# A change to a kernel

A Trainium2 kernel in raw Bass. Each change is traced through the code before it is run; then its result is given, and at the end why.

## The reference

~~~python
import numpy as np
import jax
import jax.numpy as jnp
def _softmax(x, axis=-1):
    return jax.nn.softmax(x, axis=axis)
def _gelu(x):
    return jax.nn.gelu(x, approximate=True)
def _silu(x):
    return jax.nn.silu(x)
def _sigmoid(x):
    return jax.nn.sigmoid(x)
def _layernorm(x, axis=-1, eps=1e-05):
    m = jnp.mean(x, axis=axis, keepdims=True)
    v = jnp.var(x, axis=axis, keepdims=True)
    return (x - m) / jnp.sqrt(v + eps)
def _scatter_add(tgt, idx, src, axis=0):
    return tgt.at[idx].add(src)
def _segment_sum(src, seg, n):
    return jax.ops.segment_sum(src, seg, n)
kernel_name = 'mk_seq_postln_d1_jaxref_r4_0c7530'
def setup_inputs(seed: int=0):
    np.random.seed(seed)
    _w = jnp.asarray
    def _L0_attn_setup():
        import jax, jax.numpy as jnp
        import numpy as np
        B, T, D = (1, 1024, 256)
        H, KD, VD = (16, 64, 64)
        MIN_THETA, MAX_THETA = (1.0, 10000.0)
        def _sin_cos(t, d, dtype):
            half = d // 2
            p = jnp.arange(half, dtype=dtype) / (half - 1)
            thetas = MIN_THETA * (MAX_THETA / MIN_THETA) ** p
            pos = jnp.arange(t, dtype=dtype)[:, None] / thetas[None, :]
            return (jnp.sin(pos), jnp.cos(pos))
        def _rope(x, sin, cos):
            d = x.shape[-1] // 2
            x_hi, x_lo = (x[..., :d], x[..., d:])
            y_lo = x_lo * cos + x_hi * sin
            y_hi = x_hi * cos - x_lo * sin
            return jnp.concatenate([y_lo, y_hi], axis=-1)
        key = jax.random.key(seed)
        k0, k1, k2 = jax.random.split(key, 3)
        x = jax.random.normal(k0, (B, T, D), dtype=jnp.float32)
        W_in = jax.random.normal(k1, ((2 * KD + VD) * H, D), dtype=jnp.float32) * 0.02
        b_in = jnp.zeros(((2 * KD + VD) * H,), dtype=jnp.float32)
        W_out = jax.random.normal(k2, (D, H * VD), dtype=jnp.float32) * 0.02
        b_out = jnp.zeros((D,), dtype=jnp.float32)
        return {'x': x, 'W_in': W_in, 'b_in': b_in, 'W_out': W_out, 'b_out': b_out}
    _L0_attn_in = _L0_attn_setup()
    def _L0_ffn_setup():
        import jax, jax.numpy as jnp
        import numpy as np
        N_EXPERTS = 16
        TOP_K = int(N_EXPERTS * 0.2)
        EPS = 1e-12
        key = jax.random.key(seed)
        ks = jax.random.split(key, 6)
        B, T, D, H, E = (4, 256, 256, 512, N_EXPERTS)
        x = jax.random.normal(ks[0], (B, T, D), dtype=jnp.float32)
        gate = jax.random.normal(ks[1], (D, E), dtype=jnp.float32)
        W1 = jax.random.normal(ks[2], (E, D, H), dtype=jnp.float32) * (1.0 / np.sqrt(D))
        b1 = jax.random.normal(ks[3], (E, H), dtype=jnp.float32) * 0.02
        W2 = jax.random.normal(ks[4], (E, H, D), dtype=jnp.float32) * (1.0 / np.sqrt(H))
        b2 = jax.random.normal(ks[5], (E, D), dtype=jnp.float32) * 0.02
        return {'x': x, 'gate': gate, 'W1': W1, 'b1': b1, 'W2': W2, 'b2': b2}
    _L0_ffn_in = _L0_ffn_setup()
    _d = {'L0_attn_x': _L0_attn_in['x'], 'L0_attn_W_in': _L0_attn_in['W_in'], 'L0_attn_b_in': _L0_attn_in['b_in'], 'L0_attn_W_out': _L0_attn_in['W_out'], 'L0_attn_b_out': _L0_attn_in['b_out'], 'L0_ffn_gate': _L0_ffn_in['gate'], 'L0_ffn_W1': _L0_ffn_in['W1'], 'L0_ffn_b1': _L0_ffn_in['b1'], 'L0_ffn_W2': _L0_ffn_in['W2'], 'L0_ffn_b2': _L0_ffn_in['b2']}
    _x0 = _d['L0_attn_x']
    _d['L0_attn_x'] = jax.random.normal(jax.random.fold_in(jax.random.key(seed), 1), (4, 1024, 256), dtype=_x0.dtype)
    del _x0
    return _d
def reference(L0_attn_x, L0_attn_W_in, L0_attn_b_in, L0_attn_W_out, L0_attn_b_out, L0_ffn_gate, L0_ffn_W1, L0_ffn_b1, L0_ffn_W2, L0_ffn_b2):
    def _L0_attn_ref(x, W_in, b_in, W_out, b_out):
        import jax, jax.numpy as jnp
        import numpy as np
        B, T, D = (1, 1024, 256)
        H, KD, VD = (16, 64, 64)
        MIN_THETA, MAX_THETA = (1.0, 10000.0)
        def _sin_cos(t, d, dtype):
            half = d // 2
            p = jnp.arange(half, dtype=dtype) / (half - 1)
            thetas = MIN_THETA * (MAX_THETA / MIN_THETA) ** p
            pos = jnp.arange(t, dtype=dtype)[:, None] / thetas[None, :]
            return (jnp.sin(pos), jnp.cos(pos))
        def _rope(x, sin, cos):
            d = x.shape[-1] // 2
            x_hi, x_lo = (x[..., :d], x[..., d:])
            y_lo = x_lo * cos + x_hi * sin
            y_hi = x_hi * cos - x_lo * sin
            return jnp.concatenate([y_lo, y_hi], axis=-1)
        b, t, _ = x.shape
        proj = x @ W_in.T + b_in
        i1, i2 = (KD * H, 2 * KD * H)
        q = proj[..., :i1].reshape(b, t, H, KD).transpose(0, 2, 1, 3)
        k = proj[..., i1:i2].reshape(b, t, H, KD).transpose(0, 2, 1, 3)
        v = proj[..., i2:].reshape(b, t, H, VD).transpose(0, 2, 1, 3)
        sin, cos = _sin_cos(t, KD, x.dtype)
        q = _rope(q, sin, cos)
        k = _rope(k, sin, cos)
        scale = 1.0 / np.sqrt(KD)
        att = jnp.einsum('bhqd,bhkd->bhqk', q, k) * jnp.asarray(scale, x.dtype)
        mask = jnp.tril(jnp.ones((t, t), dtype=bool))
        att = jnp.where(mask[None, None], att, jnp.asarray(-jnp.inf, x.dtype))
        att = jax.nn.softmax(att, axis=-1)
        y = jnp.einsum('bhqk,bhkd->bhqd', att, v)
        y = y.transpose(0, 2, 1, 3).reshape(b, t, H * VD)
        return y @ W_out.T + b_out
    def _L0_ffn_ref(x, gate, W1, b1, W2, b2):
        import jax, jax.numpy as jnp
        import numpy as np
        N_EXPERTS = 16
        TOP_K = int(N_EXPERTS * 0.2)
        EPS = 1e-12
        raw_gate = jax.nn.softmax(jnp.einsum('btd,de->bte', x, gate), axis=-1)
        _, topk_idx = jax.lax.top_k(raw_gate, TOP_K)
        mask = jax.nn.one_hot(topk_idx, raw_gate.shape[-1], dtype=raw_gate.dtype).sum(axis=2)
        gate_topk = mask * raw_gate
        gate_topk = gate_topk / jnp.maximum(jnp.sum(jnp.abs(gate_topk), axis=-1, keepdims=True), EPS)
        hidden = jax.nn.relu(jnp.einsum('btd,edh->bteh', x, W1) + b1)
        expert_out = jnp.einsum('bteh,ehd->bted', hidden, W2) + b2
        return jnp.einsum('bte,bted->btd', gate_topk, expert_out)
    x = L0_attn_x
    x = _layernorm(x + _L0_attn_ref(x, L0_attn_W_in, L0_attn_b_in, L0_attn_W_out, L0_attn_b_out), axis=-1)
    x = _layernorm(x + _L0_ffn_ref(x, L0_ffn_gate, L0_ffn_W1, L0_ffn_b1, L0_ffn_W2, L0_ffn_b2), axis=-1)
    return x
_drawn_inputs = setup_inputs
def setup_inputs(seed=0):
    import zlib
    import numpy as np
    out = dict(_drawn_inputs(seed))
    spreads = {'L0_attn_b_in': (0.0, 0.1), 'L0_attn_b_out': (0.0, 0.1)}
    factors = {'L0_ffn_b1': 5.124, 'L0_ffn_b2': 3.541}
    for name, (base, spread) in spreads.items():
        noise = np.random.default_rng([zlib.crc32(name.encode()), seed]).standard_normal(out[name].shape)
        drawn = base * np.exp(spread * noise) if base else spread * noise
        out[name] = jnp.asarray(drawn.astype(out[name].dtype))
    for name, factor in factors.items():
        out[name] = (out[name] * factor).astype(out[name].dtype)
    return out
~~~

## The kernel

This version passes the check below. Parts that the changes do not touch are left out, as marked.

~~~python
from contextlib import ExitStack
import numpy as np
import concourse.bass as bass
from concourse import mybir
ALU = mybir.AluOpType
ACT = mybir.ActivationFunctionType
AX_X = mybir.AxisListType.X
F32 = mybir.dt.float32
F32R = mybir.dt.float32r
BF16 = mybir.dt.bfloat16
I32 = mybir.dt.int32
U32 = mybir.dt.uint32
P = 128
B, T, D = 4, 1024, 256
H, HD = 16, 64
HALF = HD // 2
NTOK = B * T
TILES = NTOK // P
TB = T // P
DK = D // P
PAIRS = H // 2
STEPS = B * PAIRS
MASKED = -1.0e30
EPS = 1e-5
def parse(text):
    return [(w.rstrip("+-"), w.count("+") - w.count("-")) for w in text.split()]
PE_ORDER = parse("""B0.0 A0.0+ B0.1 A0.1+ A1.0+ B1.0 A1.1+ A2.0+ B1.1 X1 B2.0 A2.1+ A3.0+ B2.1 F0++ B3.0 A3.1+ D1- V8- V9- V10-
# ... lines 28 to 30 left out
ACT_ORDER = parse("""E0.0 E0.1 E1.0 E1.1 E2.0 w1 E2.1 E3.0 d1- h0++ N1- E3.1 E4.0 E4.1 h1++ E5.0 d0 h2++ E5.1 E6.0 N0 E6.1 E7.0
w0+ E8.0 E7.1 h3++ E8.1 E9.0 E9.1 E10.0 v2++ E10.1 E11.0 E11.1 v3++""")
DVE_ORDER = parse("""M11.1 M0.0+ C0 M0.1+ M1.0+ M1.1+ M2.0+ k0 M2.1+ M3.0+ k1 k2 r0++ M3.1+ R4- r1++ R5- M4.1+ k3 M4.0+ R6- R7-
M5.0+ r2++ G1- r3++ M5.1+ o1- M6.0+ R0 M6.1+ R1 M7.0+ R2 R3 G0 M7.1+ o2- M8.0+ M8.1+ M9.0+ o3- M9.1+ M10.0+
o0 M10.1+ M11.0+""")
POOL_ORDER = parse("""K11- T0 T1 T2 a0++ l0++ T3 a1++ l1++ a2++ l2++ K5 a3++ K6 l3++ K7 T8 T9 K8 T10 K9 T11 K10""")
SP_ORDER = parse("""L1+ S3+ L0++ W0++ S0++ W1++ S1++ S2++""")
UNITS = 12
ON_DIAGONAL = (0, 1, 2, 3, 8, 9, 10, 11)
P_PLACE = (1536, 2560, 3328, 3840, 0, 1024, 2048, 3072, 4096, 0, 768, 1280)
P_SIZE = 5120
D_SUMS, P_SUMS = 4, 7
MISC = [(e, ahead) for e, ahead in PE_ORDER if e[0] in "XOD"]
def both(event):
    return [event + ".0", event + ".1"] if event[0] in "AB" else [event]
PE_ORDER = [(e, ahead) for event, ahead in PE_ORDER for e in ([event] if "." in event else both(event))]
def wait_for(engine, semaphore, value, n):
    if not (isinstance(n, int) and n < 0):
        engine.wait_ge(semaphore, value)
def index_of(event):
    return int(event[1:].split(".")[0])
def key_unit(k):
    half, j = (0, k) if k < 4 else (1, k - 4)
    return half, j, 512 - 128 * max(j - 4 * half, 0)
def query_unit(u):
    if u < 4:
        return u, 0, (u + 1) * P, True
    blk = 4 + (u - 4) // 2
    return (blk, 0, 512, False) if u % 2 == 0 else (blk, 512, (blk + 1) * P - 512, True)
def misc_before(event, turn):
    i = [e for e, _ in MISC].index(event)
    while True:
        i -= 1
        e, ahead = MISC[i % len(MISC)]
        n = turn + i // len(MISC) + ahead
        if not isinstance(turn, int) or 0 <= n < STEPS:
            return e, n
        if i < -3 * len(MISC):
            return None
def attention_phase(nc, A, dram, shared):
# ... lines 71 to 74 left out
    with ExitStack() as ctx:
        def sb(name, shape, dt):
            return ctx.enter_context(nc.sbuf_tensor(name, shape, dt))
        def sem(name):
            return ctx.enter_context(nc.semaphore(name))
# ... lines 80 to 108 left out
        b_ps = ctx.enter_context(nc.psum_tensor("b_ps", [P, 2, 512], F32))
        a_ps = ctx.enter_context(nc.psum_tensor("a_ps", [P, 2, 512], F32))
        y_ps = ctx.enter_context(nc.psum_tensor("y_ps", [P, 512], F32))
        g_ps = ctx.enter_context(nc.psum_tensor("g_ps", [P, 2, 512], F32))
        t_ps = ctx.enter_context(nc.psum_tensor("t_ps", [P, 512], F32))
# ... lines 114 to 131 left out
        def flat(t):
            return t[:].rearrange("p a k c -> p (a k c)").bitcast(F32)
# ... lines 134 to 137 left out
        def x_raw(b, t):
            if b < 2:
                return x1[:, b * TB + t, :]
            if b == 2:
                return (yT, inv)[t // 4][:].rearrange("p a (i d) -> p (a i) d", d=D)[:, t % 4, :]
            return v_sb[:, 0].rearrange("p t s c -> p t (s c)")[:, t, :]
        W_UNITS = [("qk", p) for p in range(PAIRS)] + [("v", c) for c in range(PAIRS // 2)]
        X_UNITS = [(b, k, c) for b in range(B) for k in range(DK) for c in range(2)]
        WO_UNITS = [(r, c) for r in range(2) for c in range(2)]
        NW, NX = len(W_UNITS), len(X_UNITS)
        EARLY = NW + NX // B
# ... lines 149 to 161 left out
        def setup_places(u):
            if u < NW:
                return w_place[u][:, 0], w_place[u][:, 1]
            b, k, c = X_UNITS[u - NW]
            return [x_place[b][a][k][:, 512 * c:512 * c + 512] for a in range(2)]
        late_banks = [b_ps[:, i, :] for i in range(2)] + [a_ps[:, i, :] for i in range(2)]
        early_banks = late_banks + [g_ps[:, i, :] for i in range(2)]
        def setup_bank(u):
            if u < EARLY:
                return early_banks[u % 6]
            return late_banks[(u - EARLY) % 4]
        def turns(engine, turn, order):
            for it in range(-2, 5):
                turn(it, it % 4, order)
            with engine.Fori(0, STEPS // 4 - 2) as four:
                for i in (5, 6, 7, 8):
                    turn(four * 4 + i, i % 4, order)
            for it in range(STEPS - 3, STEPS + 1):
                turn(it, it % 4, order)
        def probs(k):
            w = key_unit(k)[2]
            return prob[:, P_PLACE[k]:P_PLACE[k] + 2 * w].rearrange("p (h w) -> p h w", h=2)
        block = ctx.enter_context(nc.Block())
        @block.sync
        def _(sp):
# ... lines 187 to 236 left out
            for b in range(1, B):
                sp.wait_ge(xsp[b], 64)
            def part(rows, c):
                return rows[..., 512 * c:512 * c + 512]
            def put_halves(n, s, c):
                sp.wait_ge(m["hi_done"], 4 * n + 2 * c + 2)
                sp.wait_ge(m["lo_done"], 4 * n + 2 * c + 2)
                if n >= 2:
                    sp.wait_ge(qk_ld[c][s], 64 * (n // 2))
                    sp.wait_ge(qk2_ld[c][s], 32 * (n // 2))
                for a, t in enumerate((hi, lo)):
                    sp.dma_start(part(hilo[s, a], c), part(t[:], c).bitcast(F32)).then_inc(hl_st[c], 16)
            def stack(n, s, c, second):
                sp.wait_ge(hl_st[c], 32 * (n + 1))
                for h in range(2):
                    wait_for(sp, b_fill[h], UNITS * (n - 2) + (8, UNITS)[c], n - 2)
                q_hi, k_hi, q_lo, k_lo = (part(hilo[s, a, 64 * i:64 * i + 64].rearrange("(h p) f c -> (p f) h c", h=2), c)
                                          for a in range(2) for i in range(2))
                if second:
                    for dst, src in ((q2[s][0:64, c], q_lo), (part(k2[s][0:64], c), k_hi)):
                        sp.dma_start(dst.bitcast(F32), src).then_inc(qk2_ld[c][s], 16)
                else:
                    for dst, src in ((q1[s][0:64], q_hi), (q1[s][64:P], q_hi), (k1[s][0:64], k_hi), (k1[s][64:P], k_lo)):
                        sp.dma_start(part(dst, c).bitcast(F32), src).then_inc(qk_ld[c][s], 16)
            def row(table, i):
                if isinstance(i, int):
                    return table[i]
                return table[bass.ds(i, 1)].rearrange("a p c -> (a p) c")
            def load_x(batch, c):
                sp.dma_start(xT[:, :, :, 512 * c:512 * c + 512].bitcast(F32),
                             row(xsplit, batch).rearrange("p (a k c) -> p a k c", a=2, k=DK)
                             [:, :, :, 512 * c:512 * c + 512]).then_inc(x_ld[c], 16)
            def turn(it, place):
                for e, ahead in SP_ORDER:
                    n, s, c = it + ahead, (place + ahead) % 2, index_of(e)
                    if not 0 <= n < STEPS:
                        continue
                    kind, more = e[0], (place + ahead) % PAIRS == PAIRS - 1 and n + 1 < STEPS
                    if kind == "W":
                        put_halves(n, s, c)
# ... lines 277 to 291 left out
            def store_x(it, b):
                sp.wait_ge(m["o_done"], 4 * it)
                sp.dma_start(row(xacc, b).rearrange("p (t d) -> p t d", d=D),
                             x1[:, b % 2 * TB:b % 2 * TB + TB, :] if isinstance(b, int) else
                             x1[:, bass.ds(b % 2 * TB, TB), :]).then_inc(m["x_st"], 16)
            def next_x(b):
                sp.wait_ge(m["x_st"], 16 * (b + 1))
                sp.dma_start(x1[:, b % 2 * TB:b % 2 * TB + TB, :], xv[b + 2]).then_inc(m["x_back"], 16)
# ... lines 300 to 323 left out
        def _(pool):
# ... lines 325 to 338 left out
            def turn(it, phase, order):
                for e, ahead in order:
                    n, s = it + ahead, (phase + ahead) % 2
                    if isinstance(n, int) and not 0 <= n < STEPS:
                        continue
                    kind, q = e[0], index_of(e)
                    half, cs = q % 2, slice(512 * (q // 2), 512 * (q // 2) + 512)
                    if kind == "a":
                        pool.wait_ge(m["rope_read"], 4 * n + q + 1)
                        if not (isinstance(n, int) and 4 * n + q == 0):
                            pool.wait_ge(m["hi_done"], 4 * n + q)
                            pool.wait_ge(m["lo_done"], 4 * n + q)
# ... lines 351 to 379 left out
        def _(pe):
            pe.wait_ge(m["consts"], 7)
            def transposes(u, blocks):
                if EARLY > u >= 6 or u >= EARLY + 4:
                    old = u - (6 if u < EARLY else 4)
                    pe.wait_ge(m["setup_hi"], old + 1)
                    pe.wait_ge(m["setup_lo"], old + 1)
                for i, block_ in enumerate(blocks):
                    ins = nc.tensor.transpose(setup_bank(u)[:, i * P:(i + 1) * P], block_, ident[:])
                ins.then_inc(m["setup_tr"], 1)
            def x_transposes(first, end):
                for u in range(first, end):
                    b, k, c = X_UNITS[u]
                    pe.wait_ge(x_in[b], 32 if b == 2 else 16)
                    transposes(NW + u, [x_raw(b, 4 * c + i)[:, k * P:(k + 1) * P] for i in range(4)])
            def late_transposes():
                x_transposes(EARLY - NW, NX)
                pe.wait_ge(m["wo_in"], 16)
                for i, (r, c) in enumerate(WO_UNITS):
                    transposes(NW + NX + i, [wo_raw[:, r, (4 * c + j) * P:(4 * c + j + 1) * P] for j in range(4)])
                pe.wait_ge(m["setup_lo"], NW + NX)
                pe.wait_ge(m["wo_ev"], len(WO_UNITS))
# ... lines 402 to 410 left out
            PRODUCTS = [(a, b, k) for a, b in ((0, 0), (0, 1), (1, 0)) for k in range(DK)]
# ... lines 412 to 424 left out
            def query_scores(s, h, u):
                blk, k0, w, diagonal = query_unit(u)
                out = a_ps[:, h, 0:w]
                ins = nc.tensor.matmul(out, q1[s][:, h, blk * P:(blk + 1) * P], k1[s][:, h, k0:k0 + w], start=True,
                                       stop=not diagonal, skip_group_check=True)
                if diagonal:
                    ins = nc.tensor.matmul(out[:, w - P:w], identb[:], maskb[:], start=False, stop=True,
                                           skip_group_check=True)
                ins.then_inc(a_fill[h], 1)
            def key_scores(s, h, k):
                half, j, w = key_unit(k)
                out, js, qs = b_ps[:, h, 0:w], slice(j * P, j * P + P), slice(512 * half + 512 - w, 512 * half + 512)
                nc.tensor.matmul(out, k1[s][:, h, js], q1[s][:, h, qs], start=True, stop=False, skip_group_check=True)
                ins = nc.tensor.matmul(out, k2[s][0:65, h, js], q2[s][0:65, half, h, 512 - w:512], start=False, stop=True,
                                       skip_group_check=True)
                ins.then_inc(b_fill[h], 1)
            def wait_misc(event, turn):
                old = misc_before(event, turn)
                if old:
                    e, n = old
                    i = index_of(e)
                    if e[0] == "X":
                        pe.wait_ge(m_row[i], n + 1)
                    elif e[0] == "O":
                        pe.wait_ge(m["o_done"], 4 * n + i + 1)
                    else:
                        pe.wait_ge(m["d_taken"], 2 * n + i + 1)
            def turn(it, phase, order):
                for e, ahead in order:
                    n, s, pairs = it + ahead, (phase + ahead) % 2, (phase + ahead) // 2 % 2
                    if isinstance(n, int) and not 0 <= n < STEPS:
                        continue
                    kind, q = e[0], index_of(e)
# ... lines 458 to 465 left out
                    elif kind == "B":
                        h = int(e[-1])
                        if q == 0:
                            if isinstance(n, int) and n == 0:
                                pe.wait_ge(m["ones_row"], 2)
                        if q in (0, 4):
# ... lines 472 to 476 left out
                    elif kind == "F":
                        first = isinstance(n, int) and n < 2
                        if q == 0:
                            wait_for(pe, m["v_taken"], 2 * n, n - 1)
                            if not first:
                                pe.wait_ge(w_ld[s], 16 * (n // 2 + 1))
                        else:
                            pe.wait_ge(m["rope_read"], 4 * n + (2 if q == 1 else 4))
                        if q < 2 and not first:
                            pe.wait_ge(x_ld[q], 16 * (n // PAIRS + 1))
                        if q == 2 and s == 0 and not first:
                            pe.wait_ge(m["wv_ld"], 16 * (n // 2 + 1))
                        proj_fill(s, q)
                        if isinstance(n, int) and n == 0 and q == 1:
                            late_transposes()
                    elif kind == "V":
# ... lines 493 to 534 left out
        def _(act):
            def high_halves(first, end):
                for u in range(first, end):
                    act.wait_ge(m["setup_tr"], u + 1)
                    if u >= NW and X_UNITS[u - NW] == (3, 0, 0):
                        act.wait_ge(m["wsp"], 16 * NW)
                    src = setup_bank(u)
                    if u < NW:
                        src = src.rearrange("p (k c) -> p k c", k=DK)
                    nc.scalar.activation(setup_places(u)[0], src, ACT.Copy).then_inc(m["setup_hi"], 1)
            def finish_high_halves():
                high_halves(EARLY, NW + NX)
                for i, (r, c) in enumerate(WO_UNITS):
                    act.wait_ge(m["setup_tr"], NW + NX + i + 1)
                    nc.scalar.activation(woT[:, 4 * c:4 * c + 4, r * P:(r + 1) * P],
                                         setup_bank(NW + NX + i).rearrange("p (j c) -> p j c", j=4),
                                         ACT.Copy).then_inc(m["wo_ev"], 1)
                for b in range(1, B):
                    act.wait_ge(xsp[b], 64)
            high_halves(0, EARLY)
            def turn(it, phase, order):
                for e, ahead in order:
                    n, s, pairs = it + ahead, (phase + ahead) % 2, (phase + ahead) // 2 % 2
                    if isinstance(n, int) and not 0 <= n < STEPS:
                        continue
                    kind, q = e[0], index_of(e)
# ... lines 561 to 578 left out
                    elif kind == "w":
                        act.wait_ge(m["turned"], 2 * n + q + 1)
                        wait_for(act, m_ld[q], 16 * n, n - 1)
                        nc.scalar.activation(mrow[q][:], t_ps[0:8, 0:P], ACT.Copy).then_inc(m_row[q], 1)
                        act.wait_ge(m_row[q], n + 1)
                        act.dma_start(q2[s][64:65, q].rearrange("a h (i q) -> a (h i) q", q=P).bitcast(F32), mrow[q][:].bitcast(F32))\
                            .then_inc(m_ld[q], 16)
                    elif kind == "h":
# ... lines 587 to 589 left out
                        nc.scalar.activation(hi[:, q % 2, 512 * (q // 2):512 * (q // 2) + 512], roped[:],
                                             ACT.Copy).then_inc(m["hi_done"], 1)
                        if isinstance(n, int) and n == 0 and q == 1:
                            finish_high_halves()
                    elif kind == "v":
# ... lines 595 to 598 left out
                        nc.scalar.activation(v_sb[:, pairs, t:t + 2].rearrange("p t s c -> p (t s c)"), g_ps[:, q - 2, :],
                                             ACT.Copy).then_inc(m["v_taken"], 1)
                    elif kind == "N":
                        act.wait_ge(m["pv_done"], UNITS * n + (4 if q == 0 else UNITS))
                        wait_for(act, m["o_fill"], 4 * (n - 1) + 2 * q + 2, n - 1)
                        nc.scalar.activation(yT[:, q, :], y_ps[:], ACT.Copy).then_inc(m["y_taken"], 1)
                    elif kind == "d":
                        act.wait_ge(m["d_fill"], 2 * n + q + 1)
                        wait_for(act, m["g_done"], 2 * (n - 1) + q + 1, n - 1)
                        nc.scalar.activation(inv[:, q, :], t_ps[:], ACT.Copy).then_inc(m["d_taken"], 1)
            turns(nc.scalar, turn, ACT_ORDER)
        @block.vector
        def _(dve):
            def low_halves(first, end):
                for u in range(first, end):
                    hi_part, lo_part = setup_places(u)
                    src = setup_bank(u)
                    if u < NW:
                        src = src.rearrange("p (k c) -> p k c", k=DK)
                    dve.wait_ge(m["setup_hi"], u + 1)
                    nc.vector.tensor_tensor(lo_part, src, hi_part.bitcast(F32), ALU.subtract)\
                        .then_inc(m["setup_lo"], 1)
            def v_bias():
                dve.wait_ge(m["wo_ev"], 4)
                nc.vector.tensor_scalar(vo[:], woT[:, 0, :], bias[:, 2, 0:1], None, ALU.mult).then_inc(m["vo_done"], 1)
                for p in range(1, PAIRS):
                    dve.wait_ge(m["vo_done"], p)
                    nc.vector.scalar_tensor_tensor(out=vo[:], in0=woT[:, p, :], scalar=bias[:, 2, p:p + 1], in1=vo[:],
                                                   op0=ALU.mult, op1=ALU.add).then_inc(m["vo_done"], 1)
            def turn(it, phase, order):
                for e, ahead in order:
                    n, s = it + ahead, (phase + ahead) % 2
                    if isinstance(n, int) and not 0 <= n < STEPS:
                        continue
                    kind, q = e[0], index_of(e)
# ... lines 634 to 644 left out
                    elif kind == "r":
# ... lines 646 to 653 left out
                        ins.then_inc(m["rope_read"], 1)
                        if isinstance(n, int) and n == 0 and q == 1:
                            low_halves(EARLY, NW + NX)
                            v_bias()
# ... lines 658 to 672 left out
                    elif kind == "R":
                        c, i = q // 4, q % 4
                        dve.wait_ge(m["d_taken"], 2 * n + c + 1)
                        part = inv[:, c, i * P:(i + 1) * P]
                        nc.vector.reciprocal(part, part).then_inc(inv_done[c], 1)
                    elif kind == "G":
                        dve.wait_ge(inv_done[q], 4 * (n + 1))
# ... lines 680 to 692 left out
E_, TOPK, HID = 16, 3, 512
HK = HID // P
XIN = 4
SLOT_TILES = (NTOK * TOPK + E_ * (P - 1)) // P
SLOT_TILES += -SLOT_TILES % XIN
GRP = 4
PLACES = 4
def routing_phase(nc, A, dram, S):
# ... lines 701 to 703 left out
    with ExitStack() as ctx:
        def sb(name, shape, dt):
            return ctx.enter_context(nc.sbuf_tensor(name, shape, dt))
# ... lines 707 to 713 left out
        EARLY_BIASES = 10
        HOT = 4
        BATCHES = TOPK * TILES // HOT
        LG = 8
        BY_POOL = 5
# ... lines 719 to 731 left out
        row_hot = hot[:, ends[0]:ends[1]].rearrange("p (s i c) -> p s i c", s=2, i=HOT)
        tile_hot = hot[:, ends[1]:ends[2]].rearrange("p (s i c) -> p s i c", s=2, i=HOT)
        coded = hot[:, ends[2]:ends[3]].rearrange("p (s i v c) -> p s i v c", s=2, i=HOT, v=2)
        maskb = sb("gmaskb", [P, TILES, E_], BF16)
        tot = sb("tot", [P, E_, TILES], F32)
# ... lines 737 to 745 left out
        tile_of = sb("tile_of", [P, TOPK * TILES], BF16)
        part = sb("part", [P, 1], F32)
        unused = sb("unused", [P, SLOT_TILES], F32)
        ioq = sb("ioq", [P, P], BF16)
# ... lines 750 to 753 left out
        tr_ps = ctx.enter_context(nc.psum_tensor("tr_ps", [P, 2, 512], F32))
        lg_ps = ctx.enter_context(nc.psum_tensor("lg_ps", [P, 512], F32))
        b1_ps = ctx.enter_context(nc.psum_tensor("b1_ps", [P, 512], F32))
        pre_ps = ctx.enter_context(nc.psum_tensor("pre_ps", [P, 512], F32))
        all_ps = ctx.enter_context(nc.psum_tensor("all_ps", [P, 512], F32))
        lt_ps = [all_ps, pre_ps]
        lt_sb = [tmp[:].rearrange("p t e -> p (t e)"), prob[:].rearrange("p t e -> p (t e)")]
        bb_ps = ctx.enter_context(nc.psum_tensor("bb_ps", [P, 512], F32))
        x1_in = [ctx.enter_context(nc.semaphore(f"x1_in{b}")) for b in range(B)]
# ... lines 763 to 765 left out
        m = {k: ctx.enter_context(nc.semaphore(k)) for k in names}
        block = ctx.enter_context(nc.Block())
        def part_by_dve(a):
            return a % 3 == 0
# ... lines 770 to 789 left out
        def _(pool):
# ... lines 791 to 800 left out
            for t, pattern, base, mult in ((ioq, [[1, P]], 0, 0), (unused, [[P, SLOT_TILES]], PLACES * NTOK + HOT * P, 1),
                                           (part, [[0, 1]], 1, 1)):
                pool.iota(t[:], pattern=pattern, base=base, channel_multiplier=mult,
                          allow_small_or_imprecise_dtypes=True).then_inc(m["r_const"], 1)
# ... lines 805 to 820 left out
        def _(pe):
# ... lines 822 to 828 left out
            def gate_logits(u):
                pe.wait_ge(m["r_xtt"], u + 1)
                if u >= 4 and u % 2 == 0:
                    pe.wait_ge(m["r_lt"], u // 2 - 1)
                x_cols = xtt[:, u % 2, :].rearrange("p (i k c) -> p i k c", i=2, k=DK)
                for k in range(DK):
                    ins = nc.tensor.matmul(lt_ps[u // 2 % 2][0:E_, (u % 2) * 256:(u % 2) * 256 + 256], gate[:, k, :],
                                           x_cols[:, :, k, :], start=(k == 0), stop=(k == DK - 1),
                                           skip_group_check=True)
                ins.then_inc(m["r_lg"], 1)
            def turn_logits(v):
                pe.wait_ge(m["r_lt"], v + 1)
                for i in range(4):
                    ins = nc.tensor.transpose(lg_ps[:, (4 * v + i) * E_:(4 * v + i + 1) * E_],
                                              lt_sb[v % 2][0:E_, i * P:(i + 1) * P], ident[0:E_, 0:E_])
                ins.then_inc(m["r_lgt"], 1)
            pe.wait_ge(m["r_bout"], 1)
            UNITS = TILES // 2
            for u in range(UNITS):
# ... lines 848 to 850 left out
                for i in range(2):
                    for k in range(DK):
                        ins = nc.tensor.transpose(tr_ps[:, u % 2, (2 * i + k) * P:(2 * i + k + 1) * P],
                                                  x1[:, 2 * u + i, k * P:(k + 1) * P], ident[:])
                ins.then_inc(m["r_xtr"], 1)
                if u >= 1:
                    gate_logits(u - 1)
                if u >= 4 and u % 2 == 0:
                    turn_logits(u // 2 - 2)
            gate_logits(UNITS - 1)
            turn_logits(UNITS // 2 - 2)
            turn_logits(UNITS // 2 - 1)
            pe.wait_ge(m["r_mask"], 1)
            pe.wait_ge(m["r_const"], 7)
            mb = maskb[:].rearrange("p t e -> p (t e)")
            nc.tensor.matmul(pre_ps[:], tri[:], mb, start=True, stop=True)
            nc.tensor.matmul(all_ps[:], ones[:], mb, start=True, stop=True).then_inc(m["r_pre"], 1)
            pe.wait_ge(m["r_g32"], 1)
            for u in range(2):
                for i in range(4):
                    g = 4 * u + i
                    ins = nc.tensor.transpose(tr_ps[:, u, i * P:(i + 1) * P],
                                              xtt[:, u, i * P:(i + 1) * P], ident[:])
                ins.then_inc(m["r_gtr"], 1)
            def weighted_biases(t):
                if t >= 2:
                    pe.wait_ge(m["r_bb_sb"], t - 1)
                r0 = 32 * (t % 4)
                nc.tensor.matmul((lg_ps, bb_ps)[t % 2][:, 0:D], gT[r0:r0 + 32, (t // 4) * P:(t // 4 + 1) * P],
                                 b2r[r0:r0 + 32, :], start=True, stop=True).then_inc(m["r_bb"], 1)
            pe.wait_ge(m["r_gt"], 2)
            pe.wait_ge(m["r_b2"], 64)
            for t in range(EARLY_BIASES):
                weighted_biases(t)
            for a in range(BATCHES):
                pe.wait_ge(m["r_row"], a + 1)
                pe.wait_ge(m["r_part"], a + 1)
                pe.wait_ge(m["r_code"], a + 1)
                for b in range(HOT):
                    c0 = b % 2 * 2 * SLOT_TILES
                    ins = nc.tensor.matmul(tr_ps[:, b // 2, c0:c0 + 2 * SLOT_TILES], row_hot[:, a % 2, b, :],
                                           coded[:, a % 2, b].rearrange("p v c -> p (v c)"),
                                           start=(a == 0 and b % 2 == 0), stop=(a == BATCHES - 1),
                                           skip_group_check=True)
                ins.then_inc(m["r_inv"], 1)
                if EARLY_BIASES + a < TILES:
                    weighted_biases(EARLY_BIASES + a)
        @block.scalar
        def _(act):
            def take_logits(v):
                act.wait_ge(m["r_lg"], 2 * v + 2)
                if v >= 2:
                    act.wait_ge(m["r_lgt"], v - 1)
                nc.scalar.activation(lt_sb[v % 2][0:E_, :], lt_ps[v % 2][0:E_, :], ACT.Copy).then_inc(m["r_lt"], 1)
            def take_transposes(u):
                act.wait_ge(m["r_xtr"], u + 1)
                if u >= 2:
                    act.wait_ge(m["r_lg"], u - 1)
                nc.scalar.activation(xtt[:, u % 2, :], tr_ps[:, u % 2, :], ACT.Copy).then_inc(m["r_xtt"], 1)
                if u >= 2 and u % 2 == 0:
                    take_logits(u // 2 - 1)
            for g in range(TILES // LG):
                ts = slice(g * LG, (g + 1) * LG)
                act.wait_ge(m["r_var"], g + 1)
                nc.scalar.activation(r[0][:, ts], mv[:, ts, 1], ACT.Sqrt, bias=eps[:, 0:1]).then_inc(m["r_std"], 1)
                act.wait_ge(m["r_rs"], g + 1)
                for t in range(g * LG, (g + 1) * LG):
                    nc.scalar.activation(x1[:, t, :], x1[:, t, :], ACT.Identity, bias=r[4][:, t:t + 1],
                                         scale=r[3][:, t:t + 1]).then_inc(m["r_x1"], 1)
                    if g >= 1 and t % 2 == 1:
                        take_transposes((t - LG) // 2)
            for u in range((TILES - LG) // 2, TILES // 2):
                take_transposes(u)
            take_logits(TILES // 4 - 1)
            act.wait_ge(m["r_sub"], 1)
            nc.scalar.activation(prob[:], tmp[:], ACT.Exp).then_inc(m["r_exp"], 1)
            for u in range(2):
                act.wait_ge(m["r_gtr"], u + 1)
                nc.scalar.activation(gT[:, 512 * u:512 * u + 512], tr_ps[:, u, :], ACT.Copy).then_inc(m["r_gt"], 1)
            def take_biases(t):
                act.wait_ge(m["r_bb"], t + 1)
                if t >= 2:
                    act.wait_ge(m["r_bbadd"], t - 1)
                nc.scalar.activation(biases[:, t % 2, :], (lg_ps, bb_ps)[t % 2][:, 0:D], ACT.Copy)\
                    .then_inc(m["r_bb_sb"], 1)
            for t in range(EARLY_BIASES):
                take_biases(t)
            for a in range(BATCHES):
                act.wait_ge(m["r_tile"], a + 1)
                if a >= 2:
                    act.wait_ge(m["r_inv"], a - 1)
                nc.scalar.activation(coded[:, a % 2, :, 1, :], tile_hot[:, a % 2], ACT.Copy, scale=float(a + 1))\
                    .then_inc(m["r_code"], 1)
                if not part_by_dve(a):
                    act.wait_ge(m["r_part"], a)
                    nc.scalar.activation(coded[:, a % 2, :, 0, :], tile_hot[:, a % 2], ACT.Copy, scale=part[:, 0:1])\
                        .then_inc(m["r_part"], 1)
                if EARLY_BIASES + a < TILES:
                    take_biases(EARLY_BIASES + a)
        @block.vector
        def _(dve):
            chain = [0]
            def link(ins):
                chain[0] += 1
                ins.then_inc(m["r_chain"], 1)
                dve.wait_ge(m["r_chain"], chain[0])
            def bc(ap, n):
                return ap.rearrange("p (t a) -> p t a", a=1).broadcast_to([P, ap.shape[1], n])
            def bt(ap, n):
                return ap.rearrange("p (t a) -> p t a", t=1).broadcast_to([P, n, ap.shape[1]])
            V = nc.vector
            V.memset(eps[:], EPS).then_inc(m["r_ln"], 1)
            dve.wait_ge(m["r_vo"], 1)
            V.tensor_tensor(bout[:], all_ps[:, 0:D], bout[:], ALU.add).then_inc(m["r_bout"], 1)
            dve.wait_ge(m["r_bout"], 1)
            for g in range(TILES // LG):
                ts = slice(g * LG, (g + 1) * LG)
                dve.wait_ge(x1_in[g], 16)
                for t in range(g * LG + BY_POOL, (g + 1) * LG):
                    V.tensor_tensor(x1[:, t, :], x1[:, t, :], bout[:], ALU.add).then_inc(m["r_bias_v"], 1)
                dve.wait_ge(m["r_bias_p"], BY_POOL * (g + 1))
                for i, t in enumerate(range(g * LG, (g + 1) * LG)):
                    if i == BY_POOL:
                        dve.wait_ge(m["r_bias_v"], (LG - BY_POOL) * (g + 1))
                    ins = V.bn_stats(stats[:, t, :], x1[:, t, :])
                link(ins)
                for t in range(g * LG, (g + 1) * LG):
                    ins = V.bn_aggr(mv[:, t, :], stats[:, t, :])
                ins.then_inc(m["r_var"], 1)
                dve.wait_ge(m["r_std"], g + 1)
                root, first, a, rs, shift = (r[i][:, ts] for i in range(5))
                link(V.reciprocal(first, root))
                link(V.tensor_tensor(a, first, first, ALU.mult))
                link(V.scalar_tensor_tensor(out=root, in0=mv[:, ts, 1], scalar=EPS, in1=a, op0=ALU.add, op1=ALU.mult))
                link(V.tensor_scalar(a, root, -0.5, 1.5, ALU.mult, ALU.add))
                link(V.tensor_tensor(rs, first, a, ALU.mult))
                V.scalar_tensor_tensor(out=shift, in0=mv[:, ts, 0], scalar=-1.0, in1=rs, op0=ALU.mult,
                                       op1=ALU.mult).then_inc(m["r_rs"], 1)
# ... lines 989 to 1045 left out
            dve.wait_ge(m["r_slots"], 1)
            for a in range(BATCHES):
                some = slice(HOT * a, HOT * (a + 1))
                if a >= 2:
                    dve.wait_ge(m["r_inv"], a - 1)
                    dve.wait_ge(m["r_code"], a - 1)
                V.tensor_tensor(tile_hot[:, a % 2], bt(ioq[:, 0:SLOT_TILES], HOT), bc(tile_of[:, some], SLOT_TILES),
                                ALU.is_equal).then_inc(m["r_tile"], 1)
                V.tensor_tensor(row_hot[:, a % 2], bt(ioq[:], HOT), bc(row_of[:, some], P), ALU.is_equal)\
                    .then_inc(m["r_row"], 1)
                if part_by_dve(a):
                    dve.wait_ge(m["r_tile"], a + 1)
                    dve.wait_ge(m["r_part"], a)
                    V.tensor_scalar(coded[:, a % 2, :, 0, :], tile_hot[:, a % 2], part[:, 0:1], None, ALU.mult)\
                        .then_inc(m["r_part"], 1)
                if a < E_:
# ... lines 1062 to 1070 left out
            link(V.tensor_copy(etile[:], ef[:]))
            dve.wait_ge(m["r_inv"], BATCHES)
            found = tr_ps[:, :, 0:4 * SLOT_TILES]
            spare = inc[:].rearrange("p e t -> p (e t)")
# ... lines 1075 to 1096 left out
def expert_phase(nc, A, dram, S):
    src_i, dst_i = S["src_i"], S["dst_i"]
    w1, w2, b1T, etile, ident = S["w1"], S["w2"], S["b1T"], S["etile"], S["ident"]
    with ExitStack() as ctx:
        def sb(name, shape, dt):
            return ctx.enter_context(nc.sbuf_tensor(name, shape, dt))
        def psum(name):
            return ctx.enter_context(nc.psum_tensor(name, [P, 2, 512], F32))
# ... lines 1105 to 1111 left out
        m = {k: ctx.enter_context(nc.semaphore(k)) for k in names}
        xs_ld = [ctx.enter_context(nc.semaphore(f"xs_ld{s}")) for s in range(XIN)]
        ys_st = [ctx.enter_context(nc.semaphore(f"ys_st{s}")) for s in range(2)]
        block = ctx.enter_context(nc.Block())
        LOOPS = SLOT_TILES // XIN - 1
        def done(t):
            return t + 3
        def pairs(t):
            return t // 2
        @block.gpsimd
        def _(pool):
            def gather(t):
                pool.indirect_dma_start(
                    out=xin[:, t % XIN, :], out_offset=None, in_=dram["xn"],
                    in_offset=bass.IndirectOffsetOnAxis(ap=src_i[:, t:t + 1], axis=0)).then_inc(xs_ld[t % XIN], 16)
# ... lines 1127 to 1140 left out
            def expert(t):
                return pe.value_load(etile[0:1, bass.ds(t, 1)], min_val=0, max_val=E_ - 1)
            def turn_x(t, s):
                pe.wait_ge(xs_ld[s], 16 * (t // XIN + 1))
                pe.wait_ge(m["m_xT"], done(t - 2))
                for k in range(DK):
                    ins = nc.tensor.transpose(x_ps[:, s % 2, k * P:(k + 1) * P], xin[:, s, k * P:(k + 1) * P],
                                              ident[:])
                ins.then_inc(m["m_xtr"], 1)
            def first_layer(t, s):
                pe.wait_ge(m["m_xT"], done(t))
                pe.wait_ge(m["m_w1"], done(t))
                pe.wait_ge(m["m_hT"], done(t - 2))
                for c in range(HK):
                    for k in range(DK):
                        ins = nc.tensor.matmul(h_ps[:, s, c * P:(c + 1) * P], w1_now[:, s, k, c * P:(c + 1) * P],
                                               xT[:, s, k * P:(k + 1) * P], start=(k == 0), stop=(k == DK - 1),
                                               skip_group_check=True)
                ins.then_inc(m["m_h"], 1)
            def second_layer(t, s, e):
                pe.wait_ge(m["m_hT"], done(t))
                pe.wait_ge(m["m_ytaken"], done(t - 2))
                for c in range(HK):
                    ins = nc.tensor.matmul(yo_ps[:, s, 0:D], hT[:, s, c * P:(c + 1) * P],
                                           w2[:, bass.ds(e, 1), c, :].rearrange("p a d -> p (a d)"),
                                           start=(c == 0), stop=(c == HK - 1))
                ins.then_inc(m["m_y"], 1)
            for k in ("m_xtr", "m_h", "m_y"):
                pe.sem_inc(m[k], 2)
            def step(t, s, left=XIN):
                e = expert(t)
                if left > 1:
                    first_layer(t + 1, (s + 1) % 2)
                if left > 2:
                    turn_x(t + 2, (s + 2) % XIN)
                second_layer(t, s % 2, e)
# ... lines 1177 to 1185 left out
        def _(act):
            def take_x(t, s):
                act.wait_ge(m["m_xtr"], done(t))
                act.wait_ge(m["m_h"], done(t - 2))
                nc.scalar.activation(xT[:, s, :], x_ps[:, s, 0:D], ACT.Copy).then_inc(m["m_xT"], 1)
            def take_y(t, s):
                act.wait_ge(m["m_y"], done(t))
                if not (isinstance(t, int) and t < 2):
                    act.wait_ge(ys_st[s], 16 * pairs(t))
                nc.scalar.activation(y[:, s, :], yo_ps[:, s, 0:D], ACT.Copy).then_inc(m["m_ytaken"], 1)
            for k in ("m_xT", "m_ytaken"):
                act.sem_inc(m[k], 2)
            def step(t, s, left=XIN):
                if left > 2:
                    take_x(t + 2, s % 2)
                take_y(t, s % 2)
# ... lines 1202 to 1212 left out
            def fetch_w1(t, s):
                e = dve.value_load(etile[0:1, bass.ds(t, 1)], min_val=0, max_val=E_ - 1)
                dve.wait_ge(m["m_h"], done(t - 2))
                nc.vector.tensor_copy(w1_now[:, s].rearrange("p k h -> p (k h)"),
                                      w1[:, bass.ds(e, 1)].rearrange("p a k h -> p (a k h)")).then_inc(m["m_w1"], 1)
            def take_hT(t, s):
                e = dve.value_load(etile[0:1, bass.ds(t, 1)], min_val=0, max_val=E_ - 1)
                dve.wait_ge(m["m_h"], done(t))
                dve.wait_ge(m["m_y"], done(t - 2))
                for c in range(HK):
                    ins = nc.vector.tensor_scalar(hT[:, s, c * P:(c + 1) * P], h_ps[:, s, c * P:(c + 1) * P],
                                                  b1T[:, c, bass.ds(e, 1)], 0.0, ALU.add, ALU.max)
                ins.then_inc(m["m_hT"], 1)
            def step(t, s, left=XIN):
                if left > 2:
                    fetch_w1(t + 2, s % 2)
                if left > 1:
                    take_hT(t + 1, (s + 1) % 2)
# ... lines 1231 to 1240 left out
def combine_phase(nc, A, dram, S, out):
    x1, wts = S["x1"], S["wts"]
    GROUPS = TILES // GRP
    AHEAD = 4
    SUMS_V = 2
    SUMS_P = GRP - SUMS_V
    with ExitStack() as ctx:
        def sb(name, shape, dt):
            return ctx.enter_context(nc.sbuf_tensor(name, shape, dt))
# ... lines 1250 to 1256 left out
        m = {k: ctx.enter_context(nc.semaphore(k)) for k in names}
        ld = [ctx.enter_context(nc.semaphore(f"got_ld{s}")) for s in range(AHEAD)]
        st = [ctx.enter_context(nc.semaphore(f"st{s}")) for s in range(2)]
# ... lines 1260 to 1264 left out
            def load(g):
                for i in range(GRP):
                    sp.dma_start(got[:, g % AHEAD, i].rearrange("p (k d) -> p k d", k=TOPK),
                                 ys[g * GRP + i]).then_inc(ld[g % AHEAD], 16)
# ... lines 1269 to 1280 left out
        def _(pool):
            for g in range(GROUPS):
                pool.wait_ge(ld[g % AHEAD], 16 * GRP * (g // AHEAD + 1))
                pool.wait_ge(m["c_scaled"], TOPK * SUMS_P * (g + 1))
                for k in range(TOPK):
                    for n, i in enumerate(range(SUMS_V, GRP)):
                        t = g * GRP + i
                        if k:
                            pool.wait_ge(m["c_pool"], (g * TOPK + k - 1) * SUMS_P + n + 1)
                        nc.gpsimd.tensor_tensor(x1[:, t, :], got[:, g % AHEAD, i, k * D:(k + 1) * D], x1[:, t, :],
                                                ALU.add).then_inc(m["c_pool"], 1)
        @block.scalar
        def _(act):
            def scale_rows(g):
                act.wait_ge(ld[g % AHEAD], 16 * GRP * (g // AHEAD + 1))
                for k in range(TOPK):
                    for i in range(SUMS_V, GRP):
                        rows = got[:, g % AHEAD, i, k * D:(k + 1) * D]
                        t = g * GRP + i
                        nc.scalar.activation(rows, rows, ACT.Copy, scale=wts[:, t, k:k + 1])\
                            .then_inc(m["c_scaled"], 1)
            act.wait_ge(m["c_eps"], 1)
            scale_rows(0)
            scale_rows(1)
            for g in range(GROUPS):
# ... lines 1306 to 1313 left out
                for i in range(GRP):
                    t = g * GRP + i
                    nc.scalar.activation(outb[:, g % 2, i, :], x1[:, t, :], ACT.Identity, bias=r[:, 4, t:t + 1],
                                         scale=r[:, 3, t:t + 1]).then_inc(m["c_out"], 1)
        @block.vector
        def _(dve):
            chain = [0]
            V = nc.vector
            def link(ins):
                chain[0] += 1
                ins.then_inc(m["c_chain"], 1)
                dve.wait_ge(m["c_chain"], chain[0])
            V.memset(eps[:], EPS).then_inc(m["c_eps"], 1)
            def sums(g):
                dve.wait_ge(ld[g % AHEAD], 16 * GRP * (g // AHEAD + 1))
                for k in range(TOPK):
                    for i in range(SUMS_V):
                        t = g * GRP + i
                        if k:
                            dve.wait_ge(m["c_dve"], (g * TOPK + k - 1) * SUMS_V + i + 1)
                        V.scalar_tensor_tensor(out=x1[:, t, :], in0=got[:, g % AHEAD, i, k * D:(k + 1) * D],
                                               scalar=wts[:, t, k:k + 1], in1=x1[:, t, :],
                                               op0=ALU.mult, op1=ALU.add).then_inc(m["c_dve"], 1)
            def moments(g):
                for i in range(GRP):
                    t = g * GRP + i
                    if i == 0:
                        dve.wait_ge(m["c_dve"], TOPK * SUMS_V * (g + 1))
                    if i == SUMS_V:
                        dve.wait_ge(m["c_pool"], TOPK * SUMS_P * (g + 1))
                    ins = V.bn_stats(stats[:, t, :], x1[:, t, :])
                link(ins)
                for t in range(g * GRP, (g + 1) * GRP):
                    ins = V.bn_aggr(mv[:, t, :], stats[:, t, :])
                ins.then_inc(m["c_var"], 1)
            def scales(g):
                dve.wait_ge(m["c_std"], g + 1)
                ts = slice(g * GRP, (g + 1) * GRP)
                root, first, a, rs, shift = (r[:, i, ts] for i in range(5))
                link(V.reciprocal(first, root))
                link(V.tensor_tensor(a, first, first, ALU.mult))
                link(V.scalar_tensor_tensor(out=root, in0=mv[:, ts, 1], scalar=EPS, in1=a, op0=ALU.add, op1=ALU.mult))
                link(V.tensor_scalar(a, root, -0.5, 1.5, ALU.mult, ALU.add))
                link(V.tensor_tensor(rs, first, a, ALU.mult))
                V.scalar_tensor_tensor(out=shift, in0=mv[:, ts, 0], scalar=-1.0, in1=rs, op0=ALU.mult,
                                       op1=ALU.mult).then_inc(m["c_rs"], 1)
# ... lines 1360 to 1365 left out
def post_ln_block(nc, A, dram, out):
    with ExitStack() as ctx:
        def sb(name, shape, dt):
            return ctx.enter_context(nc.sbuf_tensor(name, shape, dt))
        S = {"vo": sb("vo", [P, D], F32),
             "bout": sb("bout", [P, D], F32), "gate": sb("gate_sb", [P, DK, E_], F32),
             "small_in": ctx.enter_context(nc.semaphore("small_in"))}
# ... lines 1373 to 1377 left out
        with ExitStack() as inner:
            S["w1"] = inner.enter_context(nc.sbuf_tensor("w1", [P, E_, DK, HID], F32))
            S["w2"] = inner.enter_context(nc.sbuf_tensor("w2", [P, E_, HK, D], F32))
            S["b1T"] = inner.enter_context(nc.sbuf_tensor("b1T", [P, HK, E_], F32))
# ... lines 1382 to 1384 left out
def scratch(nc):
    shapes = {"xsplit": [B, P, 2 * DK * T], "wsplit": [PAIRS + PAIRS // 2, P, 2 * DK * 256], "xacc": [B, P, TB * D], "hilo": [2, 2, P, 2, T], "xn": [NTOK, D],
              "ys": [PLACES * NTOK + SLOT_TILES * P, D]}
    return {k: nc.dram_tensor(f"scratch_{k}", v, F32, kind="Internal").ap() for k, v in shapes.items()}
_INS = {'L0_attn_x': 'x', 'L0_attn_W_in': 'W_in', 'L0_attn_b_in': 'b_in', 'L0_attn_W_out': 'W_out',
        'L0_attn_b_out': 'b_out', 'L0_ffn_gate': 'gate', 'L0_ffn_W1': 'W1', 'L0_ffn_b1': 'b1', 'L0_ffn_W2': 'W2',
        'L0_ffn_b2': 'b2'}
def rotary_tables():
    p = np.arange(HALF, dtype=np.float32) / np.float32(HALF - 1)
    thetas = np.float32(10000.0) ** p
    pos = np.arange(T, dtype=np.float32)[:, None] / thetas[None, :]
    scale = np.float32(1.0 / np.sqrt(HD))
    def rows(table):
        return np.ascontiguousarray(np.concatenate([table.T * scale] * 2 + [table.T] * 2, axis=0))
    return rows(np.cos(pos)), rows(np.sin(pos))
def kernel(**inputs):
# ... lines 1401 to 1404 left out
    for name, short in _INS.items():
        a = np.ascontiguousarray(inputs[name])
        arrays[f"in_{name}_dram"] = a
        args[short] = nc.dram_tensor(f"in_{name}_dram", a.shape, mybir.dt.from_np(a.dtype), kind="ExternalInput").ap()
    for short, a in zip(("cos", "sin"), rotary_tables()):
        arrays[f"in_{short}_dram"] = a
        args[short] = nc.dram_tensor(f"in_{short}_dram", a.shape, F32, kind="ExternalInput").ap()
    out = nc.dram_tensor("out_0_dram", (B, T, D), F32, kind="ExternalOutput").ap()
# ... lines 1413 to 1416 left out
~~~

## The check

Each version is built for the chip and then run in the instruction-level simulator with its race detector on. The run must end, and the outputs must be finite and agree with the reference within bounds. A version can fail by a data race, a semaphore race, a deadlock, NaN or inf, wrong values, a read of memory that it has not written, or a refusal by the build. The simulator fills memory that was never written with NaN and refuses most reads of bytes that still belong to an earlier tile.

## Change 1, to the kernel above

~~~diff
--- before.py
+++ after.py
@@ -890,7 +890,7 @@
                     c0 = b % 2 * 2 * SLOT_TILES
                     ins = nc.tensor.matmul(tr_ps[:, b // 2, c0:c0 + 2 * SLOT_TILES], row_hot[:, a % 2, b, :],
                                            coded[:, a % 2, b].rearrange("p v c -> p (v c)"),
-                                           start=(a == 0 and b % 2 == 0), stop=(a == BATCHES - 1),
+                                           start=(a == 0), stop=(a == BATCHES - 1),
                                            skip_group_check=True)
                 ins.then_inc(m["r_inv"], 1)
                 if EARLY_BIASES + a < TILES:
@@ -943,7 +943,7 @@
                     .then_inc(m["r_code"], 1)
                 if not part_by_dve(a):
                     act.wait_ge(m["r_part"], a)
-                    nc.scalar.activation(coded[:, a % 2, :, 0, :], tile_hot[:, a % 2], ACT.Copy, scale=part[:, 0:1])\
+                    nc.scalar.activation(coded[:, a % 2, :, 0, :], tile_hot[:, a % 2], ACT.Identity, scale=part[:, 0:1])\
                         .then_inc(m["r_part"], 1)
                 if EARLY_BIASES + a < TILES:
                     take_biases(EARLY_BIASES + a)
~~~

### Trace

1. Hunk 1 changes the `start` flag of the slot-inverting matmuls in `routing_phase`. It was `a == 0 and b % 2 == 0` and becomes `a == 0`. It touches `tr_ps[:, 0, :]` and `tr_ps[:, 1, :]`, two PSUM banks, in trip a=0 only. Hunk 2 changes the function of one ScalarE op into `coded[:, a % 2, :, 0, :]` from `ACT.Copy` to `ACT.Identity`, with `scale=part[:, 0:1]`. No semaphore, shape or index changes.

2. Sizes for hunk 1. `SLOT_TILES = (4096*3 + 16*127)//128` = 14320//128 = 111, and `SLOT_TILES += -SLOT_TILES % XIN` makes 112. One product is 2*112 = 224 fp32 columns. b=0 writes bank 0 columns 0..223 and b=1 writes bank 0 columns 224..447; b=2 and b=3 do the same in bank 1. All write 128 partitions, hence all four quadrants. `BATCHES` = 3*32/4 = 24, so each region accumulates over a=0..23.

3. Question: can b=1 open its group with `start` while b=0's group is still open in the same bank? The Trainium skill's PSUM page says that the first-matmul flag clears the written bits of the whole 2 KiB bank in the quadrants written. It leaves the data, and a later unflagged matmul overwrites wherever the bit is clear.
   - a=0, b=0, start: bank 0 bits cleared, columns 0..223 written, their bits set.
   - a=0, b=1, start (new): bank 0 bits cleared again, columns 224..447 written and set. Columns 0..223 hold data with clear bits.
   - a=1, b=0, no start: bits clear, so columns 0..223 are overwritten. The a=0 product is gone.
   - a=1, b=1, no start: bits set, so it accumulates correctly.
   - a=2 through a=23 accumulate in both halves.
   Bank 1 behaves alike for b=2 and b=3. The products of (a=0, b=0) and (a=0, b=2) are lost; `skip_group_check=True` silences the group check rather than changing the bits.

4. Question: might the clearing be confined to the written columns? The earlier fp32 transposes `tr_ps[:, u, i * P:(i + 1) * P]` leave written bits behind, at least on columns 384..511 from i=3, in both banks. The old b=1 matmul has no start and lands on 224..447. It is right only if b=0's start cleared those columns too, otherwise gate data would be added in. The old version passes, so bank-wide clearing is what the run follows.

5. What the loss means. Batch 0 covers columns 0..3 of `row_of` and `tile_of` (`slice(HOT * a, HOT * (a + 1))`). Columns 0 and 2 are lost, 128 rows each, so 256 token-to-expert assignments vanish. Each product is a one-hot row times a one-hot slot tile, coded with `part` (1..128) and with `a + 1`. Losing it leaves zeros at that slot, exactly what an empty slot shows: 14336 slots against 12288 assignments already leave 2048 empty ones.

6. Where do such slots go? `unused` is an iota based at `PLACES * NTOK + HOT * P`, and `ys` has `PLACES * NTOK + SLOT_TILES * P` rows, so empty slots are evidently sent to spare rows past the token places. The decoding after `found = tr_ps[:, :, 0:4 * SLOT_TILES]` and the scatter are left out. On the printed layout, the 256 token rows that belonged to the lost assignments get no expert output.

7. Reader: `combine_phase` loads `ys[g * GRP + i]` into `got` as three rows per token, then multiplies by `wts` and adds to `x1`. `ys` is an `Internal` scratch tensor and no printed line prefills it. A row nobody scattered to holds the NaN fill; `V.scalar_tensor_tensor(... op0=ALU.mult, op1=ALU.add)` or ScalarE's `scale_rows` carries it into `x1`, and the layer norm spreads it over that token's output row.

8. Hunk 2. ScalarE computes func(scale*in + bias), so Identity with a `[P, 1]` scale gives the same products, integers up to 128, exact in bf16. Identity with a pointer scale already runs on `x1`, and Exp already runs with a default bias. The wait `act.wait_ge(m["r_part"], a)` and its increment stay. Neighbouring ops are untouched, so this hunk is harmless.

9. Ordering: PE waits and the `r_inv` increments are unchanged, so no race or deadlock arises. The bit loss is certain on every schedule because the four matmuls run in program order on one engine. The forecast is a failure, first seen as NaN from unwritten `ys` rows. Finite wrong values are the alternative if unseen lines fill those rows, and a direct refusal of the unwritten read is a lesser one.

Verdict before the run: it produces NaN or inf (chance of passing: 3 in 100).

### Result

The version produced NaN or inf.

~~~text
NonfiniteError: scratch_ys has 32768 nan elements, 33.33333333333333%
~~~

## Why change 1 failed

Another version passed the same check. Against the failing version:

~~~diff
--- before.py
+++ after.py
@@ -890,7 +890,7 @@
                     c0 = b % 2 * 2 * SLOT_TILES
                     ins = nc.tensor.matmul(tr_ps[:, b // 2, c0:c0 + 2 * SLOT_TILES], row_hot[:, a % 2, b, :],
                                            coded[:, a % 2, b].rearrange("p v c -> p (v c)"),
-                                           start=(a == 0), stop=(a == BATCHES - 1),
+                                           start=(a == 0 and b % 2 == 0), stop=(a == BATCHES - 1),
                                            skip_group_check=True)
                 ins.then_inc(m["r_inv"], 1)
                 if EARLY_BIASES + a < TILES:
~~~

The fault is `start=(a == 0)`. It now flags all four products of batch 0, but `tr_ps[:, b // 2, ...]` puts b=0 and b=1 in one bank (columns 0..223 and 224..447), and b=2 and b=3 in the other.

The Trainium skill's PSUM page states the deciding rule. A flagged matmul clears the written bits, not the data, of the whole 2 KiB bank in its quadrants, and an unflagged one overwrites where the bit is clear. So b=1 clears b=0's bits, and the a=1, b=0 product overwrites batch 0's contribution. The same happens to b=2 when b=3 starts. `skip_group_check=True` means no group check objects.

Each lost product carries 128 assignments. Their slots stay zero like empty ones, so no result reaches their places in `ys`. A combine load takes 128 rows of `TOPK` times `D`, or 128*3*256 = 98304 elements. One choice missing for all 128 tokens is 32768 elements, or 33.33%, matching the message. It is likely the load of tile 0, since the message names only the tensor; the decoding and scatter are left out.

Restoring `b % 2 == 0` cures it: the first start clears the bank, and the second half overwrites its clear columns. A chip would be harmed too, by the measured bit rule: the assignments are lost and stale DRAM is added (not run).

The trace in hindsight. The forecast was right. Step 3 decided it by following the bits through a=0 and a=1. Recounted, 112 tiles, 224 columns, 24 batches, 256 lost assignments and 2048 empty slots all hold. Steps 5 to 7 rested on the left-out decoding and scatter. The result settles that a whole choice of 128 tokens was left unwritten in `ys`. The NaN was reported in `scratch_ys` itself, before the multiply and layer norm that step 7 describes. Step 8's exactness in bf16 relied on the undisplayed dtype of `coded`; the passing version keeps `ACT.Identity`, so that edit is acceptable to the check.

To carry over. When a matmul's `start` condition changes, list every accumulation region sharing its PSUM bank and quadrants, and follow the written bits through the next unflagged matmul into each. Disjoint columns do not protect an open group from another group's start.
